# A change to a kernel

A Trainium2 kernel in raw Bass. Each change is traced through the code before it is run; then its result is given, and at the end why.

## The inputs

From the reference program:

~~~python
kernel_name = 'mk_dlrm_tower_d1_rec_r8_325c94'
~~~

The reference program's inputs, by name, type and shape:

~~~text
dense_ctx: float32 [2048, 16]
ids: int32 [2048, 40]
tbl_0: float32 [12500, 64]
tbl_1: float32 [1250, 64]
tbl_2: float32 [1250, 64]
tbl_3: float32 [125000, 64]
tbl_4: float32 [1250, 64]
tbl_5: float32 [12500, 64]
tbl_6: float32 [125000, 64]
tbl_7: float32 [1000, 64]
tbl_8: float32 [1000, 64]
tbl_9: float32 [125000, 64]
tbl_10: float32 [12500, 64]
tbl_11: float32 [1250, 64]
tbl_12: float32 [12500, 64]
tbl_13: float32 [1250, 64]
tbl_14: float32 [1000, 64]
tbl_15: float32 [1250, 64]
tbl_16: float32 [1250, 64]
tbl_17: float32 [1250, 64]
tbl_18: float32 [1250, 64]
tbl_19: float32 [1250, 64]
tbl_20: float32 [1000, 64]
tbl_21: float32 [1000, 64]
tbl_22: float32 [1250, 64]
tbl_23: float32 [1000, 64]
tbl_24: float32 [1250, 64]
tbl_25: float32 [12500, 64]
tbl_26: float32 [12500, 64]
tbl_27: float32 [1250, 64]
tbl_28: float32 [1250, 64]
tbl_29: float32 [12500, 64]
tbl_30: float32 [1250, 64]
tbl_31: float32 [1000, 64]
tbl_32: float32 [1000, 64]
tbl_33: float32 [1000, 64]
tbl_34: float32 [1000, 64]
tbl_35: float32 [1250, 64]
tbl_36: float32 [1250, 64]
tbl_37: float32 [1000, 64]
tbl_38: float32 [1000, 64]
tbl_39: float32 [1250, 64]
W_top1: float32 [796, 512]
b_top1: float32 [512]
W_top2: float32 [512, 256]
b_top2: float32 [256]
W_top3: float32 [256, 1]
L0_rec_W: float32 [780, 64, 64]
~~~

## The kernel

This version passes the check below.

~~~python
import concourse.bass as bass
import concourse.mybir as mybir
import numpy as np
from contextlib import ExitStack
B, F, D, DENSE = 2048, 40, 64, 16
N1, N2 = 512, 256
P128 = 128
GROUPS = 4
GB = B // GROUPS
TILES = GB // P128
PAIRS = F // 2
def unit_list():
    out = []
    for k in reversed(range(PAIRS)):
        out += [(k, jp) for jp in range(PAIRS - 1, k, -1)]
        if k % 2 == 0:
            out.append((k, k))
    return out
UNITS = unit_list()
NU = len(UNITS)
QUADS = NU // 2
ZT = 7
FIRST_QUADS = QUADS - 16 * (ZT - 1)
DENSE_ROW = 16
W_COLS = 2 * D
W_UNITS, W_SLOTS = 10, 3
W_LOADS = NU // W_UNITS
START = {}
for _n, (_k, _jp) in enumerate(UNITS):
    START.setdefault(_k, _n)
START[PAIRS - 1] = 0
def z_tile(q):
    return (0, q) if q < FIRST_QUADS else (1 + (q - FIRST_QUADS) // 16, (q - FIRST_QUADS) % 16)
def tile_end(t):
    return FIRST_QUADS + 16 * t
def z_place(block, half):
    tile, at = z_tile(block // 4)
    return 32 * (block % 4) + 2 * at + half, tile
def unit_pairs(n):
    k, jp = UNITS[n]
    if k == jp:
        return [(0, 1, 2 * k, 2 * k + 1, False), (1, 0, 2 * k + 2, 2 * k + 3, True)]
    return [(b, h, 2 * k + b, 2 * jp + h, False) for b in range(2) for h in range(2)]
def z_slot(g, t):
    return ZT if t == 0 and g % 2 else t
U_SLOTS, P_SLOTS, STAGE_SLOTS = 3, 12, 5
BATCH, LAG = 8, 4
MLP_STEPS = N1 // P128 + N2 // P128 + 1
TOTAL = GROUPS * NU
RAMP_UNITS, UNITS_PER_PAIR, PAIR_LEAD = 112, 10, 18
def boundary(n):
    return n + (BATCH - 1 - n) % BATCH + 0.5
def tr_at(m):
    if m < PAIRS:
        first = START[PAIRS - 1 - m]
        return first - 0.5 + 0.01 * m if m < 9 else min(first - 4.5, 6.4 * m - 16)
    return boundary(RAMP_UNITS + UNITS_PER_PAIR * (m - PAIRS) + PAIR_LEAD) + 0.0001 * (m % PAIRS)
def gather_after(m, i):
    if m < PAIRS:
        return 0
    return RAMP_UNITS + UNITS_PER_PAIR * (m - PAIRS) + i * UNITS_PER_PAIR // (2 * TILES)
def red_at(q):
    last = 2 * q + 1
    return min(boundary(last + LAG), TOTAL - 0.4) + 0.01 + 0.00001 * q
def mlp_at(g, m):
    at = red_at((g + 1) * QUADS - 1)
    return at + 0.01 * (m + 1) if g == GROUPS - 1 else int(at) + (m + (m >= 4) + (m == 6)) * BATCH + 0.6
def pe_order():
    steps = [(tr_at(m), ("tr", *divmod(m, PAIRS))) for m in range(GROUPS * PAIRS)]
    steps += [(n, ("main", *divmod(n, NU))) for n in range(TOTAL)]
    steps += [(red_at(q), ("red", *divmod(q, QUADS))) for q in range(GROUPS * QUADS)]
    steps += [(mlp_at(g, m), ("mlp", g, m)) for g in range(GROUPS) for m in range(MLP_STEPS)]
    return [s for _, s in sorted(steps, key=lambda x: x[0])]
PE_STEPS = pe_order()
T_USES = [s for s in PE_STEPS if s[0] in ("tr", "mlp") and s[:2] != ("mlp", GROUPS - 1)]
T_AT = {s: k for k, s in enumerate(T_USES)}
def act_order():
    steps = [(tr_at(m) + 0.000001, ("v", *divmod(m, PAIRS))) for m in range(GROUPS * PAIRS)]
    steps += [(red_at(g * QUADS + tile_end(t) - 1) + 0.000001, ("z", g, t)) for g in range(GROUPS) for t in range(ZT)]
    steps += [(mlp_at(g, m) + 0.000001, ("mlp", g, m)) for g in range(GROUPS) for m in range(MLP_STEPS)]
    return [s for _, s in sorted(steps, key=lambda x: x[0])]
def build(nc, ids, tables, dense_t, w_units, w1, b1, w2, b2, w3, y):
    fp32, i32 = mybir.dt.float32, mybir.dt.int32
    ALU = mybir.AluOpType
    ACT = mybir.ActivationFunctionType
    ctx = ExitStack()
    with ctx:
        def sb(name, shape, dt=fp32):
            return ctx.enter_context(nc.sbuf_tensor(name, shape, dt))
        def sem(name):
            return ctx.enter_context(nc.semaphore(name))
        V = sb("V", [P128, 2, PAIRS, GB])
        wf = sb("wf", [P128, W_SLOTS, W_UNITS * W_COLS])
        P = sb("P", [P128, P_SLOTS, 2, GB])
        z = sb("z", [P128, ZT + 1, GB])
        w1s = sb("w1s", [P128, ZT, N1])
        w2s = sb("w2s", [P128, N1 // P128, N2])
        w3s = sb("w3s", [P128, N2 // P128])
        b1s = sb("b1s", [P128, N1 // P128])
        b2s = sb("b2s", [P128, N2 // P128])
        h1 = sb("h1", [P128, N1 // P128, GB])
        h2 = sb("h2", [P128, N2 // P128, GB])
        ys = sb("ys", [P128, GB])
        stage = sb("stage", [P128, STAGE_SLOTS, TILES, P128])
        idx = sb("idx", [P128, GROUPS * TILES, F], i32)
        ident = sb("ident", [P128, P128])
        sel = sb("sel", [P128, 62])
        Ups = ctx.enter_context(nc.psum_tensor("Ups", [P128, U_SLOTS, 2, GB], fp32))
        Tps = ctx.enter_context(nc.psum_tensor("Tps", [P128, GB], fp32))
        Zps = ctx.enter_context(nc.psum_tensor("Zps", [P128, GB], fp32))
        idx_loaded = sem("idx_loaded")
        consts_loaded = sem("consts_loaded")
        ident_zeroed = sem("ident_zeroed")
        ident_ready = sem("ident_ready")
        sel_zeroed = sem("sel_zeroed")
        sel_ready = sem("sel_ready")
        gathered = [sem(f"gathered{n}") for n in range(STAGE_SLOTS)]
        wf_loaded = [sem(f"wf_loaded{n}") for n in range(W_SLOTS)]
        dense_loaded = sem("dense_loaded")
        tr_done = sem("tr_done")
        main_done = sem("main_done")
        red_done = sem("red_done")
        mlp_done = sem("mlp_done")
        mul_done = sem("mul_done")
        v_done = sem("v_done")
        z_done = sem("z_done")
        mlp_out = sem("mlp_out")
        y_written = sem("y_written")
        block = ctx.enter_context(nc.Block())
        def mlp_bank(g, x):
            return Ups[:, x // 2, x % 2, :] if g == GROUPS - 1 and x < 6 else Tps[:, :]
        def wait(eng, s, value):
            if value > 0:
                eng.wait_ge(s, value)
        @block.sync
        def _(sp):
            sp.dma_start(idx[:, :, :], ids).then_inc(idx_loaded, 16)
            for c in range(GROUPS * W_LOADS):
                if c == W_SLOTS:
                    for dst, src in (
                        (w1s[:, :, :], w1),
                        (w2s[:, :, :], w2.rearrange("(k p) n -> p k n", p=P128)),
                        (w3s[:, :], w3),
                        (b1s[:, :], b1),
                        (b2s[:, :], b2),
                    ):
                        sp.dma_start(dst, src).then_inc(consts_loaded, 16)
                wait(sp, main_done, (c - W_SLOTS + 1) * W_UNITS)
                x = c % W_LOADS
                sp.dma_start(wf[:, c % W_SLOTS, :], w_units[:, x * W_UNITS * W_COLS:(x + 1) * W_UNITS * W_COLS]
                             ).then_inc(wf_loaded[c % W_SLOTS], 16)
            sp.wait_ge(y_written, 16 * GROUPS)
        @block.gpsimd
        def _(pool):
            pool.memset(ident[:, :], 0.0).then_inc(ident_zeroed, 1)
            pool.wait_ge(ident_zeroed, 1)
            pool.affine_select(out=ident[:, :], in_=ident[:, :], compare_op=ALU.not_equal, fill=1.0, base=0,
                               pattern=[[-1, P128]], channel_multiplier=1).then_inc(ident_ready, 1)
            pool.wait_ge(idx_loaded, 16)
            for m in range(GROUPS * PAIRS):
                g, r = divmod(m, PAIRS)
                wait(pool, tr_done, m - STAGE_SLOTS + 1)
                for t in range(TILES):
                    for f in range(2):
                        wait(pool, mul_done, gather_after(m, 2 * t + f))
                        field = 2 * (PAIRS - 1 - r) + f
                        pool.indirect_dma_start(
                            out=stage[:, m % STAGE_SLOTS, t, D * f:D * f + D], out_offset=None, in_=tables[field][:, :],
                            in_offset=bass.IndirectOffsetOnAxis(ap=idx[:, g * TILES + t, field:field + 1], axis=0),
                        ).then_inc(gathered[m % STAGE_SLOTS], 16)
        @block.scalar
        def _(act):
            for kind, g, x in act_order():
                if kind == "v":
                    m = g * PAIRS + x
                    act.wait_ge(tr_done, m + 1)
                    wait(act, mul_done, (g - 1) * NU)
                    act.copy(V[:, g % 2, PAIRS - 1 - x, :], Tps[:, :]).then_inc(v_done, 1)
                elif kind == "z":
                    act.wait_ge(red_done, g * QUADS + tile_end(x))
                    if g and x:
                        act.wait_ge(mlp_done, (g - 1) * MLP_STEPS + 4)
                    if g > 1 and not x:
                        act.wait_ge(mlp_done, (g - 2) * MLP_STEPS + 4)
                    act.copy(z[:, z_slot(g, x), :], Zps[:, :]).then_inc(z_done, 1)
                    if x == 0:
                        act.wait_ge(z_done, g * ZT + 1)
                        act.dma_start(z[DENSE_ROW:DENSE_ROW + DENSE, z_slot(g, 0), :],
                                      dense_t[:, g * GB:(g + 1) * GB]).then_inc(dense_loaded, 16)
                else:
                    out = mlp_bank(g, x)
                    if g == 0 and x == 0:
                        act.wait_ge(consts_loaded, 16 * 5)
                    act.wait_ge(mlp_done, g * MLP_STEPS + x + 1)
                    if x < 4:
                        act.activation(h1[:, x, :], out, ACT.Relu, bias=b1s[:, x:x + 1]
                                       ).then_inc(mlp_out, 1)
                    elif x < 6:
                        act.activation(h2[:, x - 4, :], out, ACT.Relu, bias=b2s[:, x - 4:x - 3]
                                       ).then_inc(mlp_out, 1)
                    else:
                        wait(act, y_written, 16 * g)
                        act.copy(ys[0:1, :], out[0:1, :]).then_inc(mlp_out, 1)
                        act.wait_ge(mlp_out, (g + 1) * MLP_STEPS)
                        act.dma_start(y[g * GB:(g + 1) * GB, :].rearrange("n o -> o n"), ys[0:1, :]
                                      ).then_inc(y_written, 16)
        @block.vector
        def _(dve):
            dve.memset(sel[:, :], 0.0).then_inc(sel_zeroed, 1)
            dve.wait_ge(sel_zeroed, 1)
            dve.memset(sel[0:D, 30:31], 1.0).then_inc(sel_ready, 1)
            dve.memset(sel[D:P128, 31:32], 1.0).then_inc(sel_ready, 1)
            for n in range(TOTAL):
                g, x = divmod(n, NU)
                k, jp = UNITS[x]
                slot = n % U_SLOTS
                if k == jp:
                    v = V[:, g % 2, k:k + 2, :]
                else:
                    v = V[:, g % 2, jp:jp + 1, :].to_broadcast([P128, 2, GB])
                dve.wait_ge(main_done, n + 1)
                wait(dve, red_done, (n - P_SLOTS) // 2 + 1)
                dve.tensor_tensor(P[:, n % P_SLOTS, :, :], Ups[:, slot, :, :], v, ALU.mult).then_inc(mul_done, 1)
        @block.tensor
        def _(pe):
            pe.wait_ge(ident_ready, 1)
            pe.wait_ge(sel_ready, 2)
            def wait_bank(step):
                if T_AT[step] == 0:
                    return
                kind, g, x = T_USES[T_AT[step] - 1]
                if kind == "tr":
                    pe.wait_ge(v_done, g * PAIRS + x + 1)
                else:
                    pe.wait_ge(mlp_out, g * MLP_STEPS + x + 1)
            for step in PE_STEPS:
                kind, g, x = step
                if step in T_AT:
                    wait_bank(step)
                if kind == "tr":
                    m = g * PAIRS + x
                    pe.wait_ge(gathered[m % STAGE_SLOTS], 16 * 2 * TILES * (m // STAGE_SLOTS + 1))
                    for t in range(TILES):
                        last = pe.transpose(Tps[:, P128 * t:P128 * (t + 1)], stage[:, m % STAGE_SLOTS, t, :],
                                            ident[:, :])
                    last.then_inc(tr_done, 1)
                elif kind == "main":
                    n = g * NU + x
                    k, jp = UNITS[x]
                    c, u = divmod(n, W_UNITS)
                    wait(pe, mul_done, n - U_SLOTS + 1)
                    if u == 0:
                        pe.wait_ge(wf_loaded[c % W_SLOTS], 16 * (c // W_SLOTS + 1))
                    pe.wait_ge(v_done, g * PAIRS + PAIRS - k)
                    for b in range(2):
                        rows = slice(D * b, D * b + D)
                        pair = k + 1 if b and k == jp else k
                        last = pe.matmul(Ups[:, n % U_SLOTS, b, :], wf[rows, c % W_SLOTS, u * W_COLS:(u + 1) * W_COLS],
                                         V[rows, g % 2, pair, :], start=True, stop=True)
                    last.then_inc(main_done, 1)
                elif kind == "red":
                    tile, q = z_tile(x)
                    pe.wait_ge(mul_done, g * NU + 2 * x + 2)
                    if q == 0:
                        wait(pe, z_done, g * ZT + tile)
                    for strip in range(4):
                        n = g * NU + 2 * x + strip // 2
                        last = pe.matmul(Zps[32 * strip:32 * strip + 32, :],
                                         sel[:, 30 - 2 * q:62 - 2 * q], P[:, n % P_SLOTS, strip % 2, :],
                                         start=q == 0, stop=x + 1 == tile_end(tile))
                    last.then_inc(red_done, 1)
                elif x < 4:
                    out = mlp_bank(g, x)
                    if x == 0:
                        pe.wait_ge(consts_loaded, 16 * 5)
                        pe.wait_ge(dense_loaded, 16 * (g + 1))
                    for k in range(ZT):
                        if x == 0 and k in (0, ZT - 1):
                            pe.wait_ge(z_done, g * ZT + (ZT if k else ZT - 1))
                        last = pe.matmul(out, w1s[:, k, P128 * x:P128 * (x + 1)], z[:, z_slot(g, k), :],
                                         start=k == 0, stop=k == ZT - 1)
                    last.then_inc(mlp_done, 1)
                elif x < 6:
                    for k in range(4):
                        if x == 4:
                            pe.wait_ge(mlp_out, g * MLP_STEPS + k + 1)
                        last = pe.matmul(mlp_bank(g, x), w2s[:, k, P128 * (x - 4):P128 * (x - 3)], h1[:, k, :],
                                         start=k == 0, stop=k == 3)
                    last.then_inc(mlp_done, 1)
                else:
                    for k in range(2):
                        pe.wait_ge(mlp_out, g * MLP_STEPS + 5 + k)
                        last = pe.matmul(mlp_bank(g, x)[0:1, :], w3s[:, k:k + 1], h2[:, k, :], start=k == 0, stop=k == 1)
                    last.then_inc(mlp_done, 1)
def kernel(**inputs):
    import concourse.bacc as bacc
    from concourse.bass_utils import run_bass_kernel_spmd
    W = np.asarray(inputs["L0_rec_W"])
    W1 = np.asarray(inputs["W_top1"])
    first = {}
    for i in range(F):
        first[i] = sum(F - 1 - a for a in range(i))
    wu = np.zeros((2, D, NU, 2, D), W.dtype)
    w1 = np.zeros((P128, ZT, N1), W1.dtype)
    for n in range(NU):
        for block, half, i, j, turned in unit_pairs(n):
            pair = first[i] + j - i - 1
            wu[block, :, n, half, :] = W[pair].T if turned else W[pair]
            row, tile = z_place(2 * n + block, half)
            w1[row, tile] = W1[pair]
    pairs = F * (F - 1) // 2
    w1[DENSE_ROW:DENSE_ROW + DENSE, 0] = W1[pairs:]
    arrays = {
        "ids": np.ascontiguousarray(np.asarray(inputs["ids"]).reshape(B // P128, P128, F).transpose(1, 0, 2)),
        "dense_t": np.ascontiguousarray(np.asarray(inputs["dense_ctx"]).T),
        "w_units": wu.reshape(P128, NU * W_COLS),
        "w1": w1,
        "b1": np.ascontiguousarray(np.asarray(inputs["b_top1"]).reshape(-1, P128).T),
        "w2": np.ascontiguousarray(inputs["W_top2"]),
        "b2": np.ascontiguousarray(np.asarray(inputs["b_top2"]).reshape(-1, P128).T),
        "w3": np.ascontiguousarray(np.asarray(inputs["W_top3"]).reshape(-1, P128).T),
    }
    for f in range(F):
        arrays[f"tbl_{f}"] = np.ascontiguousarray(inputs[f"tbl_{f}"])
    nc = bacc.Bacc("TRN2", target_bir_lowering=False, num_devices=1)
    t = {k: nc.dram_tensor(k, a.shape, mybir.dt.from_np(a.dtype), kind="ExternalInput").ap()
         for k, a in arrays.items()}
    y = nc.dram_tensor("y", [B, 1], mybir.dt.float32, kind="ExternalOutput").ap()
    build(nc, t["ids"], [t[f"tbl_{f}"] for f in range(F)], t["dense_t"], t["w_units"], t["w1"], t["b1"],
          t["w2"], t["b2"], t["w3"], y)
    r = run_bass_kernel_spmd(nc, [arrays], core_ids=[0])
    return r.results[0]["y"]
~~~

## The check

Each version is built for the chip and then run in the instruction-level simulator with its race detector on. The run must end, and the outputs must be finite and agree with the reference within bounds. A version can fail by a data race, a semaphore race, a deadlock, NaN or inf, wrong values, a read of memory that it has not written, or a refusal by the build. The simulator fills memory that was never written with NaN and refuses most reads of bytes that still belong to an earlier tile.

## Change 1, to the kernel above

~~~diff
--- before.py
+++ after.py
@@ -5,9 +5,10 @@
 B, F, D, DENSE = 2048, 40, 64, 16
 N1, N2 = 512, 256
 P128 = 128
-GROUPS = 4
-GB = B // GROUPS
-TILES = GB // P128
+SIZES = (256, 384, 512, 512, 384)
+GROUPS = len(SIZES)
+GB = max(SIZES)
+FIRST_ROW = [sum(SIZES[:_g]) for _g in range(GROUPS)]
 PAIRS = F // 2
 def unit_list():
     out = []
@@ -44,21 +45,29 @@
 def z_slot(g, t):
     return ZT if t == 0 and g % 2 else t
 U_SLOTS, P_SLOTS, STAGE_SLOTS = 3, 12, 5
-BATCH, LAG = 8, 4
+BATCH, LAG = 4, 4
 MLP_STEPS = N1 // P128 + N2 // P128 + 1
 TOTAL = GROUPS * NU
-RAMP_UNITS, UNITS_PER_PAIR, PAIR_LEAD = 112, 10, 18
+LAND_UNITS = 4
+def gathers(m):
+    return 2 * SIZES[m // PAIRS] // P128
+def gathered_count(m):
+    return sum(gathers(x) for x in range(m % STAGE_SLOTS, m + 1, STAGE_SLOTS))
+PACE = ((2 * PAIRS * SIZES[0] // P128, 134), (113, 200), (200, 322), (256, 400), (360, 530), (PAIRS * B // 64, 880))
+def gather_after(m, i):
+    at = sum(gathers(x) for x in range(m)) + i
+    for (g0, u0), (g1, u1) in zip(PACE, PACE[1:]):
+        if g0 <= at < g1:
+            return u0 + (at - g0) * (u1 - u0) // (g1 - g0)
+    return 0
 def boundary(n):
     return n + (BATCH - 1 - n) % BATCH + 0.5
 def tr_at(m):
-    if m < PAIRS:
-        first = START[PAIRS - 1 - m]
-        return first - 0.5 + 0.01 * m if m < 9 else min(first - 4.5, 6.4 * m - 16)
-    return boundary(RAMP_UNITS + UNITS_PER_PAIR * (m - PAIRS) + PAIR_LEAD) + 0.0001 * (m % PAIRS)
-def gather_after(m, i):
-    if m < PAIRS:
-        return 0
-    return RAMP_UNITS + UNITS_PER_PAIR * (m - PAIRS) + i * UNITS_PER_PAIR // (2 * TILES)
+    g, r = divmod(m, PAIRS)
+    first = g * NU + START[PAIRS - 1 - r]
+    if g == 0:
+        return first - 0.5 + 0.01 * r if r < 14 else min(first - 4.5, 102 + 8.5 * (r - 14))
+    return min(boundary(gather_after(m, gathers(m) - 1) + LAND_UNITS), first - 1.5) + 0.0001 * r
 def red_at(q):
     last = 2 * q + 1
     return min(boundary(last + LAG), TOTAL - 0.4) + 0.01 + 0.00001 * q
@@ -101,8 +110,8 @@
         h1 = sb("h1", [P128, N1 // P128, GB])
         h2 = sb("h2", [P128, N2 // P128, GB])
         ys = sb("ys", [P128, GB])
-        stage = sb("stage", [P128, STAGE_SLOTS, TILES, P128])
-        idx = sb("idx", [P128, GROUPS * TILES, F], i32)
+        stage = sb("stage", [P128, STAGE_SLOTS, GB // P128, P128])
+        idx = sb("idx", [P128, B // P128, F], i32)
         ident = sb("ident", [P128, P128])
         sel = sb("sel", [P128, 62])
         Ups = ctx.enter_context(nc.psum_tensor("Ups", [P128, U_SLOTS, 2, GB], fp32))
@@ -128,7 +137,7 @@
         y_written = sem("y_written")
         block = ctx.enter_context(nc.Block())
         def mlp_bank(g, x):
-            return Ups[:, x // 2, x % 2, :] if g == GROUPS - 1 and x < 6 else Tps[:, :]
+            return Ups[:, x // 2, x % 2, :SIZES[g]] if g == GROUPS - 1 and x < 6 else Tps[:, :SIZES[g]]
         def wait(eng, s, value):
             if value > 0:
                 eng.wait_ge(s, value)
@@ -160,49 +169,52 @@
             for m in range(GROUPS * PAIRS):
                 g, r = divmod(m, PAIRS)
                 wait(pool, tr_done, m - STAGE_SLOTS + 1)
-                for t in range(TILES):
+                if 0 < m < PAIRS:
+                    pool.wait_ge(gathered[(m - 1) % STAGE_SLOTS], 16 * gathered_count(m - 1))
+                for t in range(SIZES[g] // P128):
                     for f in range(2):
                         wait(pool, mul_done, gather_after(m, 2 * t + f))
                         field = 2 * (PAIRS - 1 - r) + f
                         pool.indirect_dma_start(
                             out=stage[:, m % STAGE_SLOTS, t, D * f:D * f + D], out_offset=None, in_=tables[field][:, :],
-                            in_offset=bass.IndirectOffsetOnAxis(ap=idx[:, g * TILES + t, field:field + 1], axis=0),
+                            in_offset=bass.IndirectOffsetOnAxis(ap=idx[:, FIRST_ROW[g] // P128 + t, field:field + 1], axis=0),
                         ).then_inc(gathered[m % STAGE_SLOTS], 16)
         @block.scalar
         def _(act):
             for kind, g, x in act_order():
+                rows = SIZES[g]
                 if kind == "v":
                     m = g * PAIRS + x
                     act.wait_ge(tr_done, m + 1)
                     wait(act, mul_done, (g - 1) * NU)
-                    act.copy(V[:, g % 2, PAIRS - 1 - x, :], Tps[:, :]).then_inc(v_done, 1)
+                    act.copy(V[:, g % 2, PAIRS - 1 - x, :rows], Tps[:, :rows]).then_inc(v_done, 1)
                 elif kind == "z":
                     act.wait_ge(red_done, g * QUADS + tile_end(x))
                     if g and x:
                         act.wait_ge(mlp_done, (g - 1) * MLP_STEPS + 4)
                     if g > 1 and not x:
                         act.wait_ge(mlp_done, (g - 2) * MLP_STEPS + 4)
-                    act.copy(z[:, z_slot(g, x), :], Zps[:, :]).then_inc(z_done, 1)
+                    act.copy(z[:, z_slot(g, x), :rows], Zps[:, :rows]).then_inc(z_done, 1)
                     if x == 0:
                         act.wait_ge(z_done, g * ZT + 1)
-                        act.dma_start(z[DENSE_ROW:DENSE_ROW + DENSE, z_slot(g, 0), :],
-                                      dense_t[:, g * GB:(g + 1) * GB]).then_inc(dense_loaded, 16)
+                        act.dma_start(z[DENSE_ROW:DENSE_ROW + DENSE, z_slot(g, 0), :rows],
+                                      dense_t[:, FIRST_ROW[g]:FIRST_ROW[g] + rows]).then_inc(dense_loaded, 16)
                 else:
                     out = mlp_bank(g, x)
                     if g == 0 and x == 0:
                         act.wait_ge(consts_loaded, 16 * 5)
                     act.wait_ge(mlp_done, g * MLP_STEPS + x + 1)
                     if x < 4:
-                        act.activation(h1[:, x, :], out, ACT.Relu, bias=b1s[:, x:x + 1]
+                        act.activation(h1[:, x, :rows], out, ACT.Relu, bias=b1s[:, x:x + 1]
                                        ).then_inc(mlp_out, 1)
                     elif x < 6:
-                        act.activation(h2[:, x - 4, :], out, ACT.Relu, bias=b2s[:, x - 4:x - 3]
+                        act.activation(h2[:, x - 4, :rows], out, ACT.Relu, bias=b2s[:, x - 4:x - 3]
                                        ).then_inc(mlp_out, 1)
                     else:
                         wait(act, y_written, 16 * g)
-                        act.copy(ys[0:1, :], out[0:1, :]).then_inc(mlp_out, 1)
+                        act.copy(ys[0:1, :rows], out[0:1, :]).then_inc(mlp_out, 1)
                         act.wait_ge(mlp_out, (g + 1) * MLP_STEPS)
-                        act.dma_start(y[g * GB:(g + 1) * GB, :].rearrange("n o -> o n"), ys[0:1, :]
+                        act.dma_start(y[FIRST_ROW[g]:FIRST_ROW[g] + rows, :].rearrange("n o -> o n"), ys[0:1, :rows]
                                       ).then_inc(y_written, 16)
         @block.vector
         def _(dve):
@@ -213,14 +225,15 @@
             for n in range(TOTAL):
                 g, x = divmod(n, NU)
                 k, jp = UNITS[x]
-                slot = n % U_SLOTS
+                rows = SIZES[g]
                 if k == jp:
-                    v = V[:, g % 2, k:k + 2, :]
+                    v = V[:, g % 2, k:k + 2, :rows]
                 else:
-                    v = V[:, g % 2, jp:jp + 1, :].to_broadcast([P128, 2, GB])
+                    v = V[:, g % 2, jp:jp + 1, :rows].to_broadcast([P128, 2, rows])
                 dve.wait_ge(main_done, n + 1)
                 wait(dve, red_done, (n - P_SLOTS) // 2 + 1)
-                dve.tensor_tensor(P[:, n % P_SLOTS, :, :], Ups[:, slot, :, :], v, ALU.mult).then_inc(mul_done, 1)
+                dve.tensor_tensor(P[:, n % P_SLOTS, :, :rows], Ups[:, n % U_SLOTS, :, :rows], v, ALU.mult
+                                  ).then_inc(mul_done, 1)
         @block.tensor
         def _(pe):
             pe.wait_ge(ident_ready, 1)
@@ -235,12 +248,13 @@
                     pe.wait_ge(mlp_out, g * MLP_STEPS + x + 1)
             for step in PE_STEPS:
                 kind, g, x = step
+                size = SIZES[g]
                 if step in T_AT:
                     wait_bank(step)
                 if kind == "tr":
                     m = g * PAIRS + x
-                    pe.wait_ge(gathered[m % STAGE_SLOTS], 16 * 2 * TILES * (m // STAGE_SLOTS + 1))
-                    for t in range(TILES):
+                    pe.wait_ge(gathered[m % STAGE_SLOTS], 16 * gathered_count(m))
+                    for t in range(size // P128):
                         last = pe.transpose(Tps[:, P128 * t:P128 * (t + 1)], stage[:, m % STAGE_SLOTS, t, :],
                                             ident[:, :])
                     last.then_inc(tr_done, 1)
@@ -255,8 +269,8 @@
                     for b in range(2):
                         rows = slice(D * b, D * b + D)
                         pair = k + 1 if b and k == jp else k
-                        last = pe.matmul(Ups[:, n % U_SLOTS, b, :], wf[rows, c % W_SLOTS, u * W_COLS:(u + 1) * W_COLS],
-                                         V[rows, g % 2, pair, :], start=True, stop=True)
+                        last = pe.matmul(Ups[:, n % U_SLOTS, b, :size], wf[rows, c % W_SLOTS, u * W_COLS:(u + 1) * W_COLS],
+                                         V[rows, g % 2, pair, :size], start=True, stop=True)
                     last.then_inc(main_done, 1)
                 elif kind == "red":
                     tile, q = z_tile(x)
@@ -265,8 +279,8 @@
                         wait(pe, z_done, g * ZT + tile)
                     for strip in range(4):
                         n = g * NU + 2 * x + strip // 2
-                        last = pe.matmul(Zps[32 * strip:32 * strip + 32, :],
-                                         sel[:, 30 - 2 * q:62 - 2 * q], P[:, n % P_SLOTS, strip % 2, :],
+                        last = pe.matmul(Zps[32 * strip:32 * strip + 32, :size],
+                                         sel[:, 30 - 2 * q:62 - 2 * q], P[:, n % P_SLOTS, strip % 2, :size],
                                          start=q == 0, stop=x + 1 == tile_end(tile))
                     last.then_inc(red_done, 1)
                 elif x < 4:
@@ -277,20 +291,20 @@
                     for k in range(ZT):
                         if x == 0 and k in (0, ZT - 1):
                             pe.wait_ge(z_done, g * ZT + (ZT if k else ZT - 1))
-                        last = pe.matmul(out, w1s[:, k, P128 * x:P128 * (x + 1)], z[:, z_slot(g, k), :],
+                        last = pe.matmul(out, w1s[:, k, P128 * x:P128 * (x + 1)], z[:, z_slot(g, k), :size],
                                          start=k == 0, stop=k == ZT - 1)
                     last.then_inc(mlp_done, 1)
                 elif x < 6:
                     for k in range(4):
                         if x == 4:
                             pe.wait_ge(mlp_out, g * MLP_STEPS + k + 1)
-                        last = pe.matmul(mlp_bank(g, x), w2s[:, k, P128 * (x - 4):P128 * (x - 3)], h1[:, k, :],
+                        last = pe.matmul(mlp_bank(g, x), w2s[:, k, P128 * (x - 4):P128 * (x - 3)], h1[:, k, :size],
                                          start=k == 0, stop=k == 3)
                     last.then_inc(mlp_done, 1)
                 else:
                     for k in range(2):
                         pe.wait_ge(mlp_out, g * MLP_STEPS + 5 + k)
-                        last = pe.matmul(mlp_bank(g, x)[0:1, :], w3s[:, k:k + 1], h2[:, k, :], start=k == 0, stop=k == 1)
+                        last = pe.matmul(mlp_bank(g, x)[0:1, :], w3s[:, k:k + 1], h2[:, k, :size], start=k == 0, stop=k == 1)
                     last.then_inc(mlp_done, 1)
 def kernel(**inputs):
     import concourse.bacc as bacc
~~~

### Trace

1. The diff, in order.
 - Header: `SIZES` gives five groups, `GB` is 512, and `FIRST_ROW` is 0, 256, 640, 1152, 1664.
 - Schedule: `BATCH` becomes 4. New `gathers`, `gathered_count`, `PACE` and `gather_after`, and a new `tr_at`, move transposes; `BATCH` moves reductions and MLP steps.
 - Buffers: `stage` and `idx` are sized by `GB // P128` and `B // P128`. `mlp_bank` is cut to `SIZES[g]`.
 - Pool: a wait on `gathered` for 0 < m < 20, a new tile count and a new idx row.
 - ACT, DVE, PE: column slices `:rows` and `:size` on V, z, P, h1, h2, ys, Ups, Tps, Zps. The transpose waits on `gathered_count(m)`.

2. Constants and coverage. The sizes sum to 2048. First idx tiles are 0, 2, 5, 9, 13, and the last group uses 13 to 15, inside 16. `idx` keeps 16 tiles and `stage` keeps four per slot. GB stays 512, so no buffer grows. PSUM stays at 3*2 + 1 + 1 = 8 banks. No `TILES` use remains, and the `slot` name goes with its only use.

3. Units. NU = 190 + 10 = 200, QUADS = 100, `FIRST_QUADS` = 4, TOTAL = 1000, weight loads 100. START by r = 19-k is 0, 0, 2, 4, 8, 12, 18, 24, 32, 40, 50, 60, 72, 84, 98, 112, 128, 144, 162, 180.

4. Pace table. Gathers per pair are 4, 6, 8, 8, 6, in all 20*32 = 640. The last knot is `PAIRS * B // 64` = 640 and the largest `at` is 639, so only group 0 (at 0 to 79) falls through to 0. The first knot is 80, where group 1 begins.

5. Group 0 transposes. r = 0, 1 sit at -0.5 and -0.49, before main 0, which waits `v_done` 2. r = 13 sits at 83.63 before main 84. From r = 14: 93.5, 107.5, 119, 127.5, 136, 144.5, each before its START and rising.

6. Can PE block on a transpose whose gathers need a later main? Pool waits `mul_done` u, so mains through u-1 must precede the transpose.
 - Group 1, last gather at = 85+6r. r=0: u=144, placed 151.5. r=5: 202, 207.5. r=7: 219, 222.5 (the `first - 1.5` branch). r=8: 228, 230.5. r=9: 236, 238.5. r=10: 244, 248.5. r=11: 253, 258.5. r=19: 320, 327.5.
 - Group 2, at = 207+8r. r=0: 331, 335.5. r=7: 408, 415.5. r=9: 428, 435.5 against main 440. r=19: 528, 535.5.
 - Group 3: u = 538+10r. r=0 is placed at 543.5, r=9 (628) at 635.5, r=19 (728) at 735.5.
 - Group 4: r=0 u=736, placed 743.5. r=19: u=878, placed 883.5, far before main 980.
 In all of them mains through u-1 come first, and the transpose still precedes its user. That direction holds no cycle.

7. DVE behind those mains: mul 235 waits `red_done` (235-12)//2+1 = 112. Red 111 has last 223 and sits at 227.51, before the transpose at 238.5. In general main n needs mul n-3, which needs a red with last at most n-14, placed no later than last+7.51. That is below n.

8. Can ties invert transposes across groups, since the tie-break is 0.0001*r? Pairs 39/40 are at 327.5/335.5, 59/60 at 535.5/543.5, 79/80 at 735.5/743.5, and 19/20 at 144.5/151.5. Within a group the spacing is at least 7.5 units at ordinary paces, and the clamped r values (222.5, 230.5, 238.5, 248.5, 258.5) also rise. Since m order equals PE order, `tr_done` m+1 means what Pool and ACT take it to mean.

9. Stage slots. Pool waits `tr_done` m-4 before pair m, so transpose m-5 has completed. `gathered_count(m)` sums every pair of that residue up to m: m=0 gives 4, m=20 gives 4*4+6 = 22, so the wait is 352. Could pair m+5 on the same semaphore fill the count early? It is issued only after `tr_done` reports transpose m, which itself waited for the full count. The total is exact, as the Trainium skill's DMA page asks when it says only the full count means landed. The added Pool wait names pair m-1, already issued on that queue, so it depends only on its own DMA.

10. V reuse. `wait(act, mul_done, (g - 1) * NU)`: group 2 waits for 200, its first copy is at 335.5; group 3 waits 400 at 543.5; group 4 waits 600 at 743.5. Those muls finish all DVE and PE reads of group g-2. Columns written are `:rows`, and PE and DVE read the same `:size`, so no unwritten V column is read in group 0 (256 columns).

11. MLP placement with BATCH 4. For g=0 the last red is at 203.51, steps at 203.6, 207.6, 211.6, 215.6, 223.6, 227.6, 235.6. Then z(1,0) is at 211.51 and writes slot 7; z(1,1) at 243.51 waits `mlp_done` 4, issued at 215.6. No cycle appears. `T_USES` and `act_order` sort by the same positions, so the Tps wait on the preceding use also covers earlier ones through ACT's in-order increments.

12. Dense semaphore: can group 1's DMA increments meet group 0's wait for 16? ACT handles mlp(0,0), at 203.6, before z(1,0) at 211.51, and its `mlp_done` 1 comes after PE passed `dense_loaded` 16. All groups start at multiples of 200, also multiples of 4, so the same holds in each. The wait by value stays unambiguous.

13. z reuse: slot 0 in group 2 waits `mlp_done` 4, covering PE's reads; those followed the dense landing, so the copy is ordered after the old DMA. ys waits `y_written` 16*g, and SP's final wait is 80.

14. PSUM. A red tile starts with `start=q == 0` on each strip after `z_done`, writes `:size`, and ACT copies `:rows` of equal width. The PSUM page says the start clears the whole bank on the written quadrant; each strip has its own quadrant, so no open group is harmed. Transposes fill exactly size columns before ACT reads them. The last group's MLP in Ups follows red 499, which waits `mul_done` 1000, so DVE has drained those banks. Step 6 in Tps follows `v_done` 100, waited by the k=0 mains.

15. Shapes and names. `to_broadcast([P128, 2, rows])` matches the [128, 2, rows] output and Ups slice. In PE, `rows` is still the partition slice and `size` the column count, with no clash. ACT's `out` is already cut to size and matches h1, h2 and ys. Host weights and the y slices by `FIRST_ROW` agree.

16. Weighing: no fault was found. The riskiest place is the clamped group 1 transposes, where r=9 sits at 238.5 against a gather needing mul 236; `min(boundary(...), first - 1.5)` with the PACE values leaves mains through 238 ahead of it. The next is the uneven semaphore total, closed by `16 * gathered_count(m)`. The forecast is a pass.

Verdict before the run: it passes the check (chance of passing: 93 in 100).

### Result

The version passed the check. It also gave the right result on a Trainium2 chip.

## Why change 1 passed

A near version deadlocked:

~~~text
DeadlockException: Deadlock detected!
simulate(): machine quiescent with 17 timeline(s) still parked — deadlock:
  core 0 I-2903: parked on SemWait { wait: SyncWait { sync_type: semaphore, id: 115, ant_name: Some("tr_done"), wait_mode: sem_ge_imm, wait_value: Some(21), wait_reg: None }, receive_overhead_ns: 8 }
  core 0 I-3679: parked on SemWait { wait: SyncWait { sync_type: semaphore, id: 116, ant_name: Some("main_done"), wait_mode: sem_ge_imm, wait_value: Some(125), wait_reg: None }, receive_overhead_ns: 11 }
[cut]
~~~

From that version to this one:

~~~diff
--- before.py
+++ after.py
@@ -6,5 +6,5 @@
 N1, N2 = 512, 256
 P128 = 128
-SIZES = (256, 512, 512, 512, 256)
+SIZES = (256, 384, 512, 512, 384)
 GROUPS = len(SIZES)
 GB = max(SIZES)
@@ -54,14 +54,11 @@
 def gathered_count(m):
     return sum(gathers(x) for x in range(m % STAGE_SLOTS, m + 1, STAGE_SLOTS))
-FIRST_GATHERS = sum(gathers(_m) for _m in range(PAIRS))
-SECOND_GATHERS = sum(gathers(_m) for _m in range(2 * PAIRS))
+PACE = ((2 * PAIRS * SIZES[0] // P128, 134), (113, 200), (200, 322), (256, 400), (360, 530), (PAIRS * B // 64, 880))
 def gather_after(m, i):
     at = sum(gathers(x) for x in range(m)) + i
-    if at < FIRST_GATHERS:
-        return 0
-    if at < SECOND_GATHERS:
-        at -= FIRST_GATHERS
-        return 100 + 2 * at if at < 50 else 150 + at
-    return 312 + (at - SECOND_GATHERS) * 5 // 4
+    for (g0, u0), (g1, u1) in zip(PACE, PACE[1:]):
+        if g0 <= at < g1:
+            return u0 + (at - g0) * (u1 - u0) // (g1 - g0)
+    return 0
 def boundary(n):
     return n + (BATCH - 1 - n) % BATCH + 0.5
@@ -70,5 +67,5 @@
     first = g * NU + START[PAIRS - 1 - r]
     if g == 0:
-        return first - (0.5 if r < 14 else 4.5) + 0.01 * r
+        return first - 0.5 + 0.01 * r if r < 14 else min(first - 4.5, 102 + 8.5 * (r - 14))
     return min(boundary(gather_after(m, gathers(m) - 1) + LAND_UNITS), first - 1.5) + 0.0001 * r
 def red_at(q):
~~~

The weak place is the seam between group 0's last transposes and group 1's first. `tr_done` and `v_done` count in order of m. `act.wait_ge(tr_done, m + 1)` and `wait_bank` are therefore right only if PE issues transposes in that order. The code sets this rule.

In the near version, pair 20's last gather had `at` 87, so `gather_after` gave 114 and `boundary(118)` placed the transpose at 119.5. Pairs 16 to 19 stood at 123.66, 139.67, 157.68 and 175.69. PE ran pair 20 as the seventeenth transpose. ACT then waited for `tr_done` 21, which is the value in the message. PE's next Tps use, pair 16, waited for `v_done` 21 from that same ACT step. Mains 0 to 123 had gone, so DVE waited for `main_done` 125 (n = 124), the second printed wait; SP's waits on it are multiples of 10. PE's own wait is in the cut text, so that leg is traced from the code.

Here `min(first - 4.5, 102 + 8.5 * (r - 14))` brings pair 19 forward to 144.5. The first `PACE` segment gives pair 20's last gather, `at` 85, the value 144, which places the transpose at 151.5. Both edits matter: pair 20 at 151.5 against the old pair 19 at 175.69 would still be inverted (not run).

The trace in hindsight. The forecast was right. Step 8 decided it: it asked whether transposes could invert across groups, and closed it with 144.5/151.5, 327.5/335.5, 535.5/543.5 and 735.5/743.5, all of which recount. One statement there is false: "Within a group the spacing is at least 7.5 units at ordinary paces". In group 4, where no clamp acts, r=0 sits at 743.5 and r=1 (last gather `at` 531, value 743) at 747.5, 4 apart. Group 0 begins at -0.5 and -0.49, 0.01 apart. The order still rises, so the conclusion stands. Step 16 named the clamped group 1 transposes as riskiest, while the near version broke at the seam of groups 0 and 1. The passing run settles the doubts over stalled gathers in steps 6 and 7. No step rested on left-out lines.

To carry over. When a change moves steps in a sorted static schedule whose waits use cumulative counts, compute the last positions of one group and the first of the next, and check that issue order still equals the order the counts assume.
